# Start-up and tail rework of a raw Bass LoRA residual kernel: weight splitting shared between the Vector and Pool engines, an early ScalarE warm-up, and a last tile finished bank by bank

A Trainium2 kernel in raw Bass, reviewed for correctness before it was run.

## The reference

~~~python
import numpy as np
import jax
import jax.numpy as jnp
def _softmax(x, axis=-1):
    return jax.nn.softmax(x, axis=axis)
def _gelu(x):
    return jax.nn.gelu(x, approximate=True)
def _silu(x):
    return jax.nn.silu(x)
def _sigmoid(x):
    return jax.nn.sigmoid(x)
def _layernorm(x, axis=-1, eps=1e-05):
    m = jnp.mean(x, axis=axis, keepdims=True)
    v = jnp.var(x, axis=axis, keepdims=True)
    return (x - m) / jnp.sqrt(v + eps)
def _scatter_add(tgt, idx, src, axis=0):
    return tgt.at[idx].add(src)
def _segment_sum(src, seg, n):
    return jax.ops.segment_sum(src, seg, n)
kernel_name = 'mk_cond_resid_d1_seqx_r4_be2393'
def setup_inputs(seed: int=0):
    np.random.seed(seed)
    _w = jnp.asarray
    def _rec_inputs():
        import jax
        import jax.numpy as jnp
        _rk = jax.random.key(seed)
        x = -0.000125 + 0.9999 * jax.random.normal(jax.random.fold_in(_rk, 1), (128, 64, 1024), jnp.float32)
        _lenS = 64 - jax.random.randint(jax.random.fold_in(_rk, 7), (128,), 0, max(1, 64 // 4) + 1, jnp.int32)
        _lenS2 = 64 - jax.random.randint(jax.random.fold_in(_rk, 8), (128,), 0, max(1, 64 // 4) + 1, jnp.int32)
        itok_B_6_15 = jax.random.randint(jax.random.fold_in(_rk, 11), (128,), 6, 16, jnp.int32)
        return (x, itok_B_6_15)
    x, itok_B_6_15 = _rec_inputs()
    def _L0_cond_setup():
        import jax, jax.numpy as jnp
        import numpy as np
        B, S, D_IN, D_OUT = (4, 512, 1024, 1024)
        RANK, MAX_LORAS = (16, 32)
        key = jax.random.key(seed)
        ks = jax.random.split(key, 6)
        x = jax.random.normal(ks[0], (B, S, D_IN), dtype=jnp.float32)
        adapter_ids = jax.random.randint(ks[1], (B,), 0, MAX_LORAS)
        base_weight = jax.random.normal(ks[2], (D_OUT, D_IN), dtype=jnp.float32) * D_IN ** (-0.5)
        base_bias = jax.random.normal(ks[3], (D_OUT,), dtype=jnp.float32) * 0.01
        lora_A_w = jax.random.normal(ks[4], (MAX_LORAS, RANK, D_IN), dtype=jnp.float32) * D_IN ** (-0.5)
        lora_B_w = jax.random.normal(ks[5], (MAX_LORAS, D_OUT, RANK), dtype=jnp.float32) * RANK ** (-0.5)
        return {'x': x, 'adapter_ids': adapter_ids, 'base_weight': base_weight, 'base_bias': base_bias, 'lora_A_w': lora_A_w, 'lora_B_w': lora_B_w}
    _L0_cond_all = _L0_cond_setup()
    _L0_cond_in = {k: v for k, v in _L0_cond_all.items() if k in ('base_weight', 'base_bias', 'lora_A_w', 'lora_B_w')}
    del _L0_cond_all
    return {'x': x, 'itok_B_6_15': itok_B_6_15, 'L0_cond_base_weight': _L0_cond_in['base_weight'], 'L0_cond_base_bias': _L0_cond_in['base_bias'], 'L0_cond_lora_A_w': _L0_cond_in['lora_A_w'], 'L0_cond_lora_B_w': _L0_cond_in['lora_B_w']}
def reference(x, itok_B_6_15, L0_cond_base_weight, L0_cond_base_bias, L0_cond_lora_A_w, L0_cond_lora_B_w):
    import jax
    import jax.numpy as jnp
    def _L0_cond_ref(x, adapter_ids, base_weight, base_bias, lora_A_w, lora_B_w):
        import jax, jax.numpy as jnp
        import numpy as np
        B, S, D_IN, D_OUT = (4, 512, 1024, 1024)
        RANK, MAX_LORAS = (16, 32)
        result = jnp.einsum('bsd,od->bso', x, base_weight) + base_bias
        A = lora_A_w[adapter_ids]
        Bw = lora_B_w[adapter_ids]
        h = jnp.einsum('bsd,brd->bsr', x, A)
        lora_out = jnp.einsum('bsr,bor->bso', h, Bw)
        result = result + lora_out
        return result.astype(x.dtype)
    x = x + _L0_cond_ref(x, itok_B_6_15, L0_cond_base_weight, L0_cond_base_bias, L0_cond_lora_A_w, L0_cond_lora_B_w)
    return x
_drawn_inputs = setup_inputs
def setup_inputs(seed=0):
    import zlib
    import numpy as np
    out = dict(_drawn_inputs(seed))
    spreads = {}
    factors = {'L0_cond_base_bias': 8.0}
    for name, (base, spread) in spreads.items():
        noise = np.random.default_rng([zlib.crc32(name.encode()), seed]).standard_normal(out[name].shape)
        drawn = base * np.exp(spread * noise) if base else spread * noise
        out[name] = jnp.asarray(drawn.astype(out[name].dtype))
    for name, factor in factors.items():
        out[name] = (out[name] * factor).astype(out[name].dtype)
    return out
~~~

## The kernel before

This version passed the check below.

~~~python
from contextlib import ExitStack
import concourse.bass as bass
from concourse import mybir
P = 128
Q = 32
GROUP = 256
ALU = mybir.AluOpType
F32 = mybir.dt.float32
F32R = mybir.dt.float32r
I32 = mybir.dt.int32
def lora_residual(nc, x, ids, weight, bias, lora_a, lora_b, out):
    NSEQ, S, D = x.shape
    DOUT = weight.shape[0]
    NADAPT, R, _ = lora_a.shape
    NQ = P // Q
    DQ = D // NQ
    KT = DQ // Q
    SPT = P // S
    TILES = NSEQ // SPT
    XB = P // Q
    NG = DOUT // GROUP
    PPG = GROUP // P
    NW = DOUT // P
    OPT = DOUT // Q
    SIDE = DOUT - GROUP
    COLS = DOUT + 2 * Q
    assert SPT * R == Q and TILES % 2 == 0 and D == DOUT and OPT == Q and NG == 4
    def at(o):
        return o if o < SIDE else o + Q
    A_AT = (SIDE, SIDE + Q + GROUP)
    PIECES = [
        [(0, 2 * GROUP, 0, 0), (2 * GROUP, GROUP, 2 * GROUP, 0), (SIDE, GROUP + Q, SIDE, Q)],
        [(0, 2 * GROUP, 0, 0), (2 * GROUP, GROUP, 2 * GROUP, 0), (SIDE + Q, GROUP + Q, SIDE, 0)],
    ]
    H_AT = (0, GROUP)
    OUT_N = (2 * GROUP, GROUP, GROUP)
    GROUP_ORDER = [0, NG - 1, 1, 2]
    PANEL_ORDER = [PPG * g + i for g in GROUP_ORDER for i in range(PPG)]
    x_rows = x.rearrange("n s d -> (n s) d")
    out_rows = out.rearrange("n s d -> (n s) d")
    with ExitStack() as ctx:
        def sb(name, shape, dt=F32):
            return ctx.enter_context(nc.sbuf_tensor(name, shape, dt))
        def psum(name, shape):
            return ctx.enter_context(nc.psum_tensor(name, shape, F32))
        def sem(name):
            return ctx.enter_context(nc.semaphore(name))
        w_raw = sb("w_raw", [P, NW, XB, DQ])
        w_turned = sb("w_turned", [P, 2, KT, P])
        w_high = sb("w_high", [P, KT, COLS], F32R)
        w_low = sb("w_low", [P, KT, COLS], F32R)
        x_raw = sb("x_raw", [P, 2, XB, DQ])
        x_turned = sb("x_turned", [P, KT, P])
        x_split = sb("x_split", [P, 2, 2, KT, P], F32R)
        a_raw = sb("a_raw", [P, 2, SPT, R * D // P])
        a_turned = sb("a_turned", [P, KT, Q])
        b_raw = sb("b_raw", [Q, 2, SPT, OPT * R])
        b_turned = sb("b_turned", [Q, DOUT])
        b_moving = sb("b_moving", [P, DOUT], F32R)
        h_split = sb("h_split", [P, 3, Q], F32R)
        h_stat = sb("h_stat", [P, P], F32R)
        ident = sb("ident", [P, P])
        ident32 = sb("ident32", [P, Q])
        bias_all = sb("bias_all", [P, DOUT])
        result = sb("result", [P, 2, DOUT])
        ids_in = sb("ids_in", [1, NSEQ], I32)
        ids_f = sb("ids_f", [1, NSEQ])
        ids_neg = sb("ids_neg", [1, NSEQ])
        ids_ok = sb("ids_ok", [1, NSEQ], I32)
        acc = [[psum(f"acc{b}{n}", [P, 2 * GROUP]) for n in range(3)] for b in range(2)]
        h_turned = psum("h_turned", [P, 2 * GROUP])
        ids_landed = sem("ids_landed")
        bias_landed = sem("bias_landed")
        w_landed = [sem(f"w_landed{g}") for g in range(NG)]
        x_landed = [sem(f"x_landed{b}") for b in range(2)]
        a_landed = [sem(f"a_landed{b}") for b in range(2)]
        b_landed = [sem(f"b_landed{b}") for b in range(2)]
        stored = [sem(f"stored{b}") for b in range(2)]
        zeroed = sem("zeroed")
        h_zeroed = sem("h_zeroed")
        ident_ready = sem("ident_ready")
        ids_step = sem("ids_step")
        w_plus_i = sem("w_plus_i")
        w_is_turned = sem("w_is_turned")
        w_high_ready = sem("w_high_ready")
        w_ready = sem("w_ready")
        x_is_turned = sem("x_is_turned")
        x_high_ready = sem("x_high_ready")
        x_ready = sem("x_ready")
        a_is_turned = sem("a_is_turned")
        a_high_ready = sem("a_high_ready")
        a_ready = sem("a_ready")
        b_is_turned = sem("b_is_turned")
        b_high_ready = sem("b_high_ready")
        b_ready = sem("b_ready")
        h_done = sem("h_done")
        h_high_ready = sem("h_high_ready")
        h_split_ready = sem("h_split_ready")
        h_is_turned = sem("h_is_turned")
        h_stat_ready = sem("h_stat_ready")
        base_done = sem("base_done")
        lora_done = sem("lora_done")
        result_ready = sem("result_ready")
        def from_tile(first, t):
            return not isinstance(t, int) or t >= first
        def steps(eng, one_step):
            with eng.Fori(1, TILES // 2 - 1) as pair:
                one_step(2 * pair, 0, pair, True, True)
                one_step(2 * pair + 1, 1, pair, True, True)
            one_step(TILES - 2, 0, TILES // 2 - 1, False, True)
            one_step(TILES - 1, 1, TILES // 2 - 1, False, False)
        block = ctx.enter_context(nc.Block())
        def load_w(eng, g):
            for q in range(NQ):
                eng.dma_start(
                    w_raw[Q * q:Q * q + Q, PPG * g:PPG * g + PPG].rearrange("p i k c -> p (i k) c"),
                    weight[GROUP * g:GROUP * g + GROUP, DQ * q:DQ * q + DQ].rearrange("(k p) c -> p k c", p=Q),
                ).then_inc(w_landed[g], 16)
        @block.sync
        def _(sp):
            def adapters(t):
                return [sp.value_load(ids_ok[0:1, bass.ds(SPT * t + s, 1)], min_val=0, max_val=NADAPT - 1)
                        for s in range(SPT)]
            def load_x(t, b):
                if from_tile(2, t):
                    sp.wait_ge(x_is_turned, t - 1)
                for q in range(NQ):
                    sp.dma_start(
                        x_raw[Q * q:Q * q + Q, b],
                        x_rows[bass.ds(P * t, P), DQ * q:DQ * q + DQ].rearrange("(k p) c -> p k c", p=Q),
                    ).then_inc(x_landed[b], 16)
            def load_a(t, b):
                chosen = adapters(t)
                if from_tile(2, t):
                    sp.wait_ge(a_is_turned, t - 1)
                for s in range(SPT):
                    sp.dma_start(
                        a_raw[:, b, s, :],
                        lora_a[bass.ds(chosen[s], 1)].rearrange("a r (v c) -> (a v) r c", c=R * D // P),
                    ).then_inc(a_landed[b], 16)
            def load_b(t, b):
                chosen = adapters(t)
                if from_tile(2, t):
                    sp.wait_ge(b_is_turned, t - 1)
                for s in range(SPT):
                    sp.dma_start(
                        b_raw[:, b, s, :],
                        lora_b[bass.ds(chosen[s], 1)].rearrange("a (p o) r -> (a p) (o r)", p=Q),
                    ).then_inc(b_landed[b], 16)
            def store(t, b):
                sp.wait_ge(result_ready, t + 1)
                sp.dma_start(out_rows[bass.ds(P * t, P), :], result[:, b, :]).then_inc(stored[b], 16)
            sp.dma_start(ids_in[:, :], ids.rearrange("(a n) -> a n", a=1)).then_inc(ids_landed, 16)
            load_x(0, 0)
            load_x(1, 1)
            sp.wait_ge(ids_step, 4)
            load_a(0, 0)
            load_a(1, 1)
            load_w(sp, GROUP_ORDER[2])
            load_w(sp, GROUP_ORDER[3])
            load_b(0, 0)
            load_b(1, 1)
            sp.dma_start(bias_all[:, :], bias.rearrange("(a n) -> a n", a=1).to_broadcast([P, DOUT])
                         ).then_inc(bias_landed, 16)
            load_x(2, 0)
            load_x(3, 1)
            load_a(2, 0)
            load_a(3, 1)
            load_b(2, 0)
            store(0, 0)
            def step(t, b, pair, two_more, one_more):
                if two_more:
                    load_x(t + 2, b)
                    load_a(t + 2, b)
                if one_more:
                    load_b(t + 1, 1 - b)
                store(t - 1, 1 - b)
            steps(sp, step)
            store(TILES - 1, 1)
            for b in range(2):
                sp.wait_ge(stored[b], 16 * (TILES // 2))
        @block.gpsimd
        def _(pool):
            for tile in (ident, ident32):
                nc.gpsimd.memset(tile[:, :], 0.0).then_inc(zeroed, 1)
            nc.gpsimd.memset(h_split[:, :, :].bitcast(F32), 0.0).then_inc(h_zeroed, 1)
            pool.wait_ge(zeroed, 2)
            for q in range(NQ):
                nc.gpsimd.affine_select(out=ident32[:, :], in_=ident32[:, :], compare_op=ALU.not_equal,
                                        fill=1.0, base=-Q * q, pattern=[[-1, Q]],
                                        channel_multiplier=1).then_inc(ident_ready, 1)
                pool.wait_ge(ident_ready, q + 1)
            nc.gpsimd.affine_select(out=ident[:, :], in_=ident[:, :], compare_op=ALU.not_equal, fill=1.0,
                                    base=0, pattern=[[-1, P]], channel_multiplier=1).then_inc(ident_ready, 1)
            pool.wait_ge(ident_ready, NQ + 1)
            for n, i in enumerate(PANEL_ORDER):
                if n % PPG == 0:
                    if n > 0:
                        pool.wait_ge(w_plus_i, XB * n)
                    pool.wait_ge(w_landed[i // PPG], 16 * NQ)
                q, c = P * i // DQ, P * i % DQ
                for k in range(XB):
                    diagonal = w_raw[Q * q:Q * q + Q, i, k, c + Q * k:c + Q * k + Q]
                    nc.gpsimd.tensor_tensor(diagonal, diagonal, ident32[Q * q:Q * q + Q, :],
                                            ALU.add).then_inc(w_plus_i, 1)
        @block.scalar
        def _(act):
            def high_x(t, b):
                act.wait_ge(x_is_turned, t + 1)
                if from_tile(2, t):
                    act.wait_ge(base_done, t - 1)
                nc.scalar.copy(x_split[:, b, 0], x_turned[:, :, :]).then_inc(x_high_ready, 1)
            def high_a(t, b):
                act.wait_ge(a_is_turned, t + 1)
                if from_tile(2, t):
                    act.wait_ge(base_done, t - 1)
                nc.scalar.copy(w_high[:, :, A_AT[b]:A_AT[b] + Q], a_turned[:, :, :]).then_inc(a_high_ready, 1)
            def high_b(t):
                act.wait_ge(b_is_turned, t + 1)
                if from_tile(1, t):
                    act.wait_ge(lora_done, t)
                nc.scalar.copy(b_moving[0:Q, :], b_turned[:, :])
                nc.scalar.copy(b_moving[Q:2 * Q, :], b_turned[:, :]).then_inc(b_high_ready, 1)
            def copy_h(t):
                act.wait_ge(h_is_turned, t + 1)
                nc.scalar.copy(h_stat[0:3 * Q, :], h_turned[0:3 * Q, 0:P]).then_inc(h_stat_ready, 1)
            def high_w(n):
                i = PANEL_ORDER[n]
                act.wait_ge(w_is_turned, n + 1)
                nc.scalar.copy(w_high[:, :, at(P * i):at(P * i) + P], w_turned[:, n % 2]).then_inc(w_high_ready, 1)
            load_w(act, GROUP_ORDER[0])
            load_w(act, GROUP_ORDER[1])
            high_x(0, 0)
            high_w(0)
            high_w(1)
            high_x(1, 1)
            high_a(0, 0)
            high_a(1, 1)
            for n in range(2, NW):
                high_w(n)
            copy_h(0)
            high_b(0)
            high_x(2, 0)
            high_a(2, 0)
            high_b(1)
            def step(t, b, pair, two_more, one_more):
                if one_more:
                    high_x(t + 1, 1 - b)
                    high_a(t + 1, 1 - b)
                copy_h(t - 1)
                high_b(t)
            steps(act, step)
            copy_h(TILES - 1)
        @block.tensor
        def _(pe):
            PASSES = ((0, w_high), (0, w_low), (1, w_high))
            def turn_h(t):
                pe.wait_ge(h_split_ready, t + 1)
                nc.tensor.transpose(h_turned[0:3 * Q, 0:P],
                                    h_split[:, :, :].bitcast(F32).rearrange("p a c -> p (a c)"),
                                    ident[:, :]).then_inc(h_is_turned, 1)
            def lora(t, b):
                pe.wait_ge(h_stat_ready, t + 1)
                pe.wait_ge(b_ready, t + 1)
                for n, (_, _, first, begin) in enumerate(PIECES[b]):
                    mm = nc.tensor.matmul(acc[b][n][:, begin:begin + OUT_N[n]], h_stat[0:3 * Q, :],
                                          b_moving[0:3 * Q, first:first + OUT_N[n]],
                                          start=False, stop=True, skip_group_check=True)
                mm.then_inc(lora_done, 1)
            def group(g, t):
                n = {0: 0, 1: 0, 2: 1, 3: 2}[g]
                col, width = (PIECES[t][2][0:2] if g == NG - 1 else (GROUP * g, GROUP))
                begin = GROUP * (g % 2) if n == 0 else 0
                for k in range(KT):
                    for part, w in PASSES:
                        mm = nc.tensor.matmul(acc[t][n][:, begin:begin + width], x_split[:, t, part, k, :],
                                              w[:, k, col:col + width],
                                              start=(begin == 0 and k == 0 and part == 0 and w is w_high),
                                              stop=False, skip_group_check=True)
                return mm
            pe.wait_ge(w_ready, PPG)
            for t in range(2):
                pe.wait_ge(x_ready, t + 1)
                group(GROUP_ORDER[0], t)
            pe.wait_ge(w_ready, 2 * PPG)
            for t in range(2):
                pe.wait_ge(a_ready, t + 1)
                group(GROUP_ORDER[1], t).then_inc(h_done, 1)
            pe.wait_ge(w_ready, 3 * PPG)
            group(GROUP_ORDER[2], 0)
            group(GROUP_ORDER[2], 1)
            pe.wait_ge(ident_ready, NQ + 1)
            turn_h(0)
            pe.wait_ge(w_ready, 4 * PPG)
            group(GROUP_ORDER[3], 0).then_inc(base_done, 1)
            lora(0, 0)
            group(GROUP_ORDER[3], 1).then_inc(base_done, 1)
            def step(t, b, pair, two_more, one_more):
                pe.wait_ge(x_ready, t + 1)
                pe.wait_ge(a_ready, t + 1)
                pe.wait_ge(result_ready, t - 1)
                for k in range(KT):
                    for part, w in PASSES:
                        for n, (col, width, _, _) in enumerate(PIECES[b]):
                            mm = nc.tensor.matmul(acc[b][n][:, 0:width], x_split[:, b, part, k, :],
                                                  w[:, k, col:col + width],
                                                  start=(k == 0 and part == 0 and w is w_high),
                                                  stop=False, skip_group_check=True)
                    if k == KT - 1:
                        mm.then_inc(base_done, 1)
                    if k == 2:
                        turn_h(t - 1)
                    if k == 4:
                        lora(t - 1, 1 - b)
            steps(pe, step)
            turn_h(TILES - 1)
            lora(TILES - 1, 1)
        @block.vector
        def _(dve):
            def turn_x(t, b, landed):
                dve.wait_ge(x_landed[b], 16 * NQ * landed)
                if from_tile(1, t):
                    dve.wait_ge(x_ready, t)
                nc.vector.transpose(
                    x_turned[:, :, :].rearrange("p j (k c) -> p k j c", c=Q),
                    x_raw[:, b].rearrange("p k (j c) -> p k j c", c=Q),
                ).then_inc(x_is_turned, 1)
            def low_x(t, b):
                dve.wait_ge(x_high_ready, t + 1)
                nc.vector.tensor_tensor(x_split[:, b, 1], x_turned[:, :, :], x_split[:, b, 0].bitcast(F32),
                                        ALU.subtract).then_inc(x_ready, 1)
            def turn_a(t, b, landed):
                dve.wait_ge(a_landed[b], 16 * SPT * landed)
                if from_tile(1, t):
                    dve.wait_ge(a_ready, t)
                turned = a_turned[:, :, :].rearrange("p (u j) (s r) -> p s j u r", u=Q // R, s=SPT)
                for s in range(SPT):
                    ins = nc.vector.transpose(turned[:, s], a_raw[:, b, s, :])
                ins.then_inc(a_is_turned, 1)
            def low_a(t, b):
                dve.wait_ge(a_high_ready, t + 1)
                cols = slice(A_AT[b], A_AT[b] + Q)
                nc.vector.tensor_tensor(w_low[:, :, cols], a_turned[:, :, :], w_high[:, :, cols].bitcast(F32),
                                        ALU.subtract).then_inc(a_ready, 1)
            def split_h(t, b):
                dve.wait_ge(h_done if isinstance(t, int) and t < 2 else base_done, t + 1)
                if from_tile(1, t):
                    dve.wait_ge(h_is_turned, t)
                def own(s):
                    own_h = acc[b][2][S * s:S * s + S, H_AT[b] + R * s:H_AT[b] + R * s + R]
                    return own_h, h_split[S * s:S * s + S, :, R * s:R * s + R]
                for s in range(SPT):
                    own_h, parts = own(s)
                    for part in (0, 2):
                        nc.vector.tensor_copy(parts[:, part, :], own_h).then_inc(h_high_ready, 1)
                dve.wait_ge(h_high_ready, 2 * SPT * (t + 1))
                for s in range(SPT):
                    own_h, parts = own(s)
                    ins = nc.vector.tensor_tensor(parts[:, 1, :], own_h, parts[:, 0, :].bitcast(F32), ALU.subtract)
                ins.then_inc(h_split_ready, 1)
            def turn_b(t, b, landed):
                dve.wait_ge(b_landed[b], 16 * SPT * landed)
                if from_tile(1, t):
                    dve.wait_ge(b_ready, t)
                nc.vector.transpose(
                    b_turned[:, :].rearrange("p (c o) -> p o c", c=Q),
                    b_raw[:, b].rearrange("p s (o r) -> p o s r", r=R),
                ).then_inc(b_is_turned, 1)
            def low_b(t):
                dve.wait_ge(b_high_ready, t + 1)
                nc.vector.tensor_tensor(b_moving[2 * Q:3 * Q, :], b_turned[:, :], b_moving[0:Q, :].bitcast(F32),
                                        ALU.subtract).then_inc(b_ready, 1)
            def finish(t, b, landed):
                dve.wait_ge(lora_done, t + 1)
                if from_tile(2, t):
                    dve.wait_ge(stored[b], 16 * landed)
                for n, (_, _, first, begin) in enumerate(PIECES[b]):
                    cols = slice(first, first + OUT_N[n])
                    ins = nc.vector.tensor_tensor(result[:, b, cols], acc[b][n][:, begin:begin + OUT_N[n]],
                                                  bias_all[:, cols], ALU.add)
                ins.then_inc(result_ready, 1)
            def turn_w(n):
                i = PANEL_ORDER[n]
                dve.wait_ge(w_plus_i, XB * (n + 1))
                if n >= 2:
                    dve.wait_ge(w_ready, n - 1)
                nc.vector.transpose(
                    w_turned[:, n % 2].rearrange("p j (k c) -> p k j c", c=Q),
                    w_raw[:, i].rearrange("p k (j c) -> p k j c", c=Q),
                ).then_inc(w_is_turned, 1)
            def low_w(n):
                i = PANEL_ORDER[n]
                dve.wait_ge(w_high_ready, n + 1)
                cols = slice(at(P * i), at(P * i) + P)
                nc.vector.tensor_tensor(w_low[:, :, cols], w_turned[:, n % 2], w_high[:, :, cols].bitcast(F32),
                                        ALU.subtract).then_inc(w_ready, 1)
            turn_x(0, 0, 1)
            dve.wait_ge(ids_landed, 16)
            nc.vector.tensor_copy(ids_f[:, :], ids_in[:, :]).then_inc(ids_step, 1)
            dve.wait_ge(ids_step, 1)
            nc.vector.tensor_scalar(ids_neg[:, :], ids_f[:, :], 0.0, float(NADAPT), ALU.is_lt, ALU.mult).then_inc(ids_step, 1)
            dve.wait_ge(ids_step, 2)
            nc.vector.tensor_tensor(ids_f[:, :], ids_f[:, :], ids_neg[:, :], ALU.add).then_inc(ids_step, 1)
            dve.wait_ge(ids_step, 3)
            nc.vector.tensor_scalar(ids_ok[:, :], ids_f[:, :], 0.0, float(NADAPT - 1), ALU.max, ALU.min).then_inc(ids_step, 1)
            low_x(0, 0)
            turn_w(0)
            turn_w(1)
            low_w(0)
            low_w(1)
            turn_x(1, 1, 1)
            turn_a(0, 0, 1)
            low_x(1, 1)
            low_a(0, 0)
            turn_a(1, 1, 1)
            low_a(1, 1)
            for n in range(2, NW):
                turn_w(n)
                low_w(n)
            dve.wait_ge(h_zeroed, 1)
            split_h(0, 0)
            turn_b(0, 0, 1)
            low_b(0)
            turn_x(2, 0, 2)
            turn_a(2, 0, 2)
            low_x(2, 0)
            low_a(2, 0)
            dve.wait_ge(bias_landed, 16)
            finish(0, 0, 0)
            turn_b(1, 1, 1)
            low_b(1)
            def step(t, b, pair, two_more, one_more):
                split_h(t - 1, 1 - b)
                if one_more:
                    turn_x(t + 1, 1 - b, pair + 1 + b)
                    turn_a(t + 1, 1 - b, pair + 1 + b)
                    low_x(t + 1, 1 - b)
                    low_a(t + 1, 1 - b)
                finish(t - 1, 1 - b, pair - 1 + b)
                turn_b(t, b, pair + 1)
                low_b(t)
            steps(dve, step)
            split_h(TILES - 1, 1)
            finish(TILES - 1, 1, TILES // 2 - 1)
_INS = ["x", "itok_B_6_15", "L0_cond_base_weight", "L0_cond_base_bias", "L0_cond_lora_A_w", "L0_cond_lora_B_w"]
def kernel(**inputs):
    import numpy as np
    import concourse.bacc as bacc
    from concourse.bass_utils import run_bass_kernel_spmd
    nc = bacc.Bacc("TRN2", target_bir_lowering=False, num_devices=1)
    arrays, args = {}, []
    for name in _INS:
        a = np.ascontiguousarray(inputs[name])
        arrays[f"in_{name}"] = a
        args.append(nc.dram_tensor(f"in_{name}", a.shape, mybir.dt.from_np(a.dtype), kind="ExternalInput").ap())
    shape = arrays["in_x"].shape
    args.append(nc.dram_tensor("out", shape, F32, kind="ExternalOutput").ap())
    lora_residual(nc, *args)
    ran = run_bass_kernel_spmd(nc, [arrays], core_ids=[0])
    return ran.results[0]["out"]
~~~

## The change

The change shortens the start and the end of the kernel. At the start, `w_turned` grows to four buffers and `a_turned` to two, Pool computes the low parts of the odd weight panels while DVE computes the even ones, one weight group moves to the SP queue, and ScalarE runs a tiny copy early so that its first-use cost falls while loads are in flight. At the end, the last tile is computed one PSUM bank at a time in `LAST_ORDER`. Its h columns come first, so the LoRA update, the bias add and the store of each bank overlap the remaining matmuls.

~~~diff
--- before.py
+++ after.py
@@ -23,8 +23,9 @@
     NW = DOUT // P
     OPT = DOUT // Q
     SIDE = DOUT - GROUP
     COLS = DOUT + 2 * Q
+    WBUFS = 4
     assert SPT * R == Q and TILES % 2 == 0 and D == DOUT and OPT == Q and NG == 4
     def at(o):
         return o if o < SIDE else o + Q
     A_AT = (SIDE, SIDE + Q + GROUP)
@@ -33,9 +34,11 @@
         [(0, 2 * GROUP, 0, 0), (2 * GROUP, GROUP, 2 * GROUP, 0), (SIDE + Q, GROUP + Q, SIDE, 0)],
     ]
     H_AT = (0, GROUP)
     OUT_N = (2 * GROUP, GROUP, GROUP)
+    FIRST_H = (0, 1, TILES - 1)
     GROUP_ORDER = [0, NG - 1, 1, 2]
+    LAST_ORDER = (2, 0, 1)
     PANEL_ORDER = [PPG * g + i for g in GROUP_ORDER for i in range(PPG)]
     x_rows = x.rearrange("n s d -> (n s) d")
     out_rows = out.rearrange("n s d -> (n s) d")
     with ExitStack() as ctx:
@@ -45,22 +48,23 @@
             return ctx.enter_context(nc.psum_tensor(name, shape, F32))
         def sem(name):
             return ctx.enter_context(nc.semaphore(name))
         w_raw = sb("w_raw", [P, NW, XB, DQ])
-        w_turned = sb("w_turned", [P, 2, KT, P])
+        w_turned = sb("w_turned", [P, WBUFS, KT, P])
         w_high = sb("w_high", [P, KT, COLS], F32R)
         w_low = sb("w_low", [P, KT, COLS], F32R)
         x_raw = sb("x_raw", [P, 2, XB, DQ])
         x_turned = sb("x_turned", [P, KT, P])
         x_split = sb("x_split", [P, 2, 2, KT, P], F32R)
         a_raw = sb("a_raw", [P, 2, SPT, R * D // P])
-        a_turned = sb("a_turned", [P, KT, Q])
+        a_turned = sb("a_turned", [P, 2, KT, Q])
         b_raw = sb("b_raw", [Q, 2, SPT, OPT * R])
         b_turned = sb("b_turned", [Q, DOUT])
         b_moving = sb("b_moving", [P, DOUT], F32R)
         h_split = sb("h_split", [P, 3, Q], F32R)
         h_stat = sb("h_stat", [P, P], F32R)
         ident = sb("ident", [P, P])
+        warm = sb("warm", [1, 1])
         ident32 = sb("ident32", [P, Q])
         bias_all = sb("bias_all", [P, DOUT])
         result = sb("result", [P, 2, DOUT])
         ids_in = sb("ids_in", [1, NSEQ], I32)
@@ -75,16 +79,17 @@
         x_landed = [sem(f"x_landed{b}") for b in range(2)]
         a_landed = [sem(f"a_landed{b}") for b in range(2)]
         b_landed = [sem(f"b_landed{b}") for b in range(2)]
         stored = [sem(f"stored{b}") for b in range(2)]
+        stored_last = sem("stored_last")
         zeroed = sem("zeroed")
         h_zeroed = sem("h_zeroed")
         ident_ready = sem("ident_ready")
         ids_step = sem("ids_step")
         w_plus_i = sem("w_plus_i")
         w_is_turned = sem("w_is_turned")
         w_high_ready = sem("w_high_ready")
-        w_ready = sem("w_ready")
+        w_ready = [sem("w_ready_even"), sem("w_ready_odd")]
         x_is_turned = sem("x_is_turned")
         x_high_ready = sem("x_high_ready")
         x_ready = sem("x_ready")
         a_is_turned = sem("a_is_turned")
@@ -99,17 +104,18 @@
         h_is_turned = sem("h_is_turned")
         h_stat_ready = sem("h_stat_ready")
         base_done = sem("base_done")
         lora_done = sem("lora_done")
+        last_bank_done = sem("last_bank_done")
+        last_bank_ready = sem("last_bank_ready")
         result_ready = sem("result_ready")
         def from_tile(first, t):
             return not isinstance(t, int) or t >= first
         def steps(eng, one_step):
             with eng.Fori(1, TILES // 2 - 1) as pair:
-                one_step(2 * pair, 0, pair, True, True)
-                one_step(2 * pair + 1, 1, pair, True, True)
-            one_step(TILES - 2, 0, TILES // 2 - 1, False, True)
-            one_step(TILES - 1, 1, TILES // 2 - 1, False, False)
+                one_step(2 * pair, 0, pair, True)
+                one_step(2 * pair + 1, 1, pair, True)
+            one_step(TILES - 2, 0, TILES // 2 - 1, False)
         block = ctx.enter_context(nc.Block())
         def load_w(eng, g):
             for q in range(NQ):
                 eng.dma_start(
@@ -152,8 +158,9 @@
                 sp.dma_start(out_rows[bass.ds(P * t, P), :], result[:, b, :]).then_inc(stored[b], 16)
             sp.dma_start(ids_in[:, :], ids.rearrange("(a n) -> a n", a=1)).then_inc(ids_landed, 16)
             load_x(0, 0)
             load_x(1, 1)
+            load_w(sp, GROUP_ORDER[1])
             sp.wait_ge(ids_step, 4)
             load_a(0, 0)
             load_a(1, 1)
             load_w(sp, GROUP_ORDER[2])
@@ -167,19 +174,23 @@
             load_a(2, 0)
             load_a(3, 1)
             load_b(2, 0)
             store(0, 0)
-            def step(t, b, pair, two_more, one_more):
+            def step(t, b, pair, two_more):
                 if two_more:
                     load_x(t + 2, b)
                     load_a(t + 2, b)
-                if one_more:
-                    load_b(t + 1, 1 - b)
+                load_b(t + 1, 1 - b)
                 store(t - 1, 1 - b)
             steps(sp, step)
-            store(TILES - 1, 1)
+            store(TILES - 2, 0)
+            for i, n in enumerate(LAST_ORDER):
+                cols = slice(PIECES[1][n][2], PIECES[1][n][2] + OUT_N[n])
+                sp.wait_ge(last_bank_ready, i + 1)
+                sp.dma_start(out_rows[P * (TILES - 1):P * TILES, cols], result[:, 1, cols]).then_inc(stored_last, 16)
+            sp.wait_ge(stored_last, 16 * len(LAST_ORDER))
             for b in range(2):
-                sp.wait_ge(stored[b], 16 * (TILES // 2))
+                sp.wait_ge(stored[b], 16 * (TILES // 2 - b))
         @block.gpsimd
         def _(pool):
             for tile in (ident, ident32):
                 nc.gpsimd.memset(tile[:, :], 0.0).then_inc(zeroed, 1)
@@ -192,18 +203,35 @@
                 pool.wait_ge(ident_ready, q + 1)
             nc.gpsimd.affine_select(out=ident[:, :], in_=ident[:, :], compare_op=ALU.not_equal, fill=1.0,
                                     base=0, pattern=[[-1, P]], channel_multiplier=1).then_inc(ident_ready, 1)
             pool.wait_ge(ident_ready, NQ + 1)
-            for n, i in enumerate(PANEL_ORDER):
-                if n % PPG == 0:
-                    if n > 0:
-                        pool.wait_ge(w_plus_i, XB * n)
-                    pool.wait_ge(w_landed[i // PPG], 16 * NQ)
-                q, c = P * i // DQ, P * i % DQ
-                for k in range(XB):
-                    diagonal = w_raw[Q * q:Q * q + Q, i, k, c + Q * k:c + Q * k + Q]
-                    nc.gpsimd.tensor_tensor(diagonal, diagonal, ident32[Q * q:Q * q + Q, :],
-                                            ALU.add).then_inc(w_plus_i, 1)
+            def add_identity(g):
+                pool.wait_ge(w_landed[GROUP_ORDER[g]], 16 * NQ)
+                if g > 0:
+                    pool.wait_ge(w_plus_i, XB * PPG * g)
+                for i in PANEL_ORDER[PPG * g:PPG * g + PPG]:
+                    q, c = P * i // DQ, P * i % DQ
+                    for k in range(XB):
+                        diagonal = w_raw[Q * q:Q * q + Q, i, k, c + Q * k:c + Q * k + Q]
+                        nc.gpsimd.tensor_tensor(diagonal, diagonal, ident32[Q * q:Q * q + Q, :],
+                                                ALU.add).then_inc(w_plus_i, 1)
+            def low_w(g, identities):
+                n = PPG * g + 1
+                pool.wait_ge(w_plus_i, XB * PPG * identities)
+                pool.wait_ge(w_high_ready, n + 1)
+                cols = slice(at(P * PANEL_ORDER[n]), at(P * PANEL_ORDER[n]) + P)
+                nc.gpsimd.tensor_tensor(w_low[:, :, cols], w_turned[:, n % WBUFS], w_high[:, :, cols].bitcast(F32),
+                                        ALU.subtract).then_inc(w_ready[1], 1)
+            add_identity(0)
+            low_w(0, 1)
+            pool.wait_ge(w_ready[1], 1)
+            add_identity(1)
+            add_identity(2)
+            low_w(1, 3)
+            pool.wait_ge(w_ready[1], 2)
+            add_identity(3)
+            low_w(2, 4)
+            low_w(3, 4)
         @block.scalar
         def _(act):
             def high_x(t, b):
                 act.wait_ge(x_is_turned, t + 1)
@@ -213,9 +241,9 @@
             def high_a(t, b):
                 act.wait_ge(a_is_turned, t + 1)
                 if from_tile(2, t):
                     act.wait_ge(base_done, t - 1)
-                nc.scalar.copy(w_high[:, :, A_AT[b]:A_AT[b] + Q], a_turned[:, :, :]).then_inc(a_high_ready, 1)
+                nc.scalar.copy(w_high[:, :, A_AT[b]:A_AT[b] + Q], a_turned[:, b]).then_inc(a_high_ready, 1)
             def high_b(t):
                 act.wait_ge(b_is_turned, t + 1)
                 if from_tile(1, t):
                     act.wait_ge(lora_done, t)
@@ -226,31 +254,34 @@
                 nc.scalar.copy(h_stat[0:3 * Q, :], h_turned[0:3 * Q, 0:P]).then_inc(h_stat_ready, 1)
             def high_w(n):
                 i = PANEL_ORDER[n]
                 act.wait_ge(w_is_turned, n + 1)
-                nc.scalar.copy(w_high[:, :, at(P * i):at(P * i) + P], w_turned[:, n % 2]).then_inc(w_high_ready, 1)
+                nc.scalar.copy(w_high[:, :, at(P * i):at(P * i) + P], w_turned[:, n % WBUFS]).then_inc(w_high_ready, 1)
             load_w(act, GROUP_ORDER[0])
-            load_w(act, GROUP_ORDER[1])
+            act.wait_ge(zeroed, 1)
+            nc.scalar.copy(warm[:, :], ident[0:1, 0:1])
             high_x(0, 0)
             high_w(0)
             high_w(1)
             high_x(1, 1)
-            high_a(0, 0)
-            high_a(1, 1)
             for n in range(2, NW):
                 high_w(n)
+                if n == 3:
+                    high_a(0, 0)
+                    high_a(1, 1)
             copy_h(0)
             high_b(0)
             high_x(2, 0)
             high_a(2, 0)
             high_b(1)
-            def step(t, b, pair, two_more, one_more):
-                if one_more:
-                    high_x(t + 1, 1 - b)
-                    high_a(t + 1, 1 - b)
+            def step(t, b, pair, two_more):
+                high_x(t + 1, 1 - b)
+                high_a(t + 1, 1 - b)
                 copy_h(t - 1)
                 high_b(t)
             steps(act, step)
+            copy_h(TILES - 2)
+            high_b(TILES - 1)
             copy_h(TILES - 1)
         @block.tensor
         def _(pe):
             PASSES = ((0, w_high), (0, w_low), (1, w_high))
@@ -258,15 +289,18 @@
                 pe.wait_ge(h_split_ready, t + 1)
                 nc.tensor.transpose(h_turned[0:3 * Q, 0:P],
                                     h_split[:, :, :].bitcast(F32).rearrange("p a c -> p (a c)"),
                                     ident[:, :]).then_inc(h_is_turned, 1)
+            def lora_bank(b, n):
+                _, _, first, begin = PIECES[b][n]
+                return nc.tensor.matmul(acc[b][n][:, begin:begin + OUT_N[n]], h_stat[0:3 * Q, :],
+                                        b_moving[0:3 * Q, first:first + OUT_N[n]],
+                                        start=False, stop=True, skip_group_check=True)
             def lora(t, b):
                 pe.wait_ge(h_stat_ready, t + 1)
                 pe.wait_ge(b_ready, t + 1)
-                for n, (_, _, first, begin) in enumerate(PIECES[b]):
-                    mm = nc.tensor.matmul(acc[b][n][:, begin:begin + OUT_N[n]], h_stat[0:3 * Q, :],
-                                          b_moving[0:3 * Q, first:first + OUT_N[n]],
-                                          start=False, stop=True, skip_group_check=True)
+                for n in range(3):
+                    mm = lora_bank(b, n)
                 mm.then_inc(lora_done, 1)
             def group(g, t):
                 n = {0: 0, 1: 0, 2: 1, 3: 2}[g]
                 col, width = (PIECES[t][2][0:2] if g == NG - 1 else (GROUP * g, GROUP))
@@ -277,26 +311,29 @@
                                               w[:, k, col:col + width],
                                               start=(begin == 0 and k == 0 and part == 0 and w is w_high),
                                               stop=False, skip_group_check=True)
                 return mm
-            pe.wait_ge(w_ready, PPG)
+            def w_group_ready(g):
+                for panels in w_ready:
+                    pe.wait_ge(panels, g + 1)
+            w_group_ready(0)
             for t in range(2):
                 pe.wait_ge(x_ready, t + 1)
                 group(GROUP_ORDER[0], t)
-            pe.wait_ge(w_ready, 2 * PPG)
+            w_group_ready(1)
             for t in range(2):
                 pe.wait_ge(a_ready, t + 1)
                 group(GROUP_ORDER[1], t).then_inc(h_done, 1)
-            pe.wait_ge(w_ready, 3 * PPG)
+            w_group_ready(2)
             group(GROUP_ORDER[2], 0)
             group(GROUP_ORDER[2], 1)
             pe.wait_ge(ident_ready, NQ + 1)
             turn_h(0)
-            pe.wait_ge(w_ready, 4 * PPG)
+            w_group_ready(3)
             group(GROUP_ORDER[3], 0).then_inc(base_done, 1)
             lora(0, 0)
             group(GROUP_ORDER[3], 1).then_inc(base_done, 1)
-            def step(t, b, pair, two_more, one_more):
+            def step(t, b, pair, two_more):
                 pe.wait_ge(x_ready, t + 1)
                 pe.wait_ge(a_ready, t + 1)
                 pe.wait_ge(result_ready, t - 1)
                 for k in range(KT):
@@ -312,10 +349,32 @@
                         turn_h(t - 1)
                     if k == 4:
                         lora(t - 1, 1 - b)
             steps(pe, step)
-            turn_h(TILES - 1)
-            lora(TILES - 1, 1)
+            pe.wait_ge(x_ready, TILES)
+            pe.wait_ge(a_ready, TILES)
+            pe.wait_ge(result_ready, TILES - 2)
+            for i, n in enumerate(LAST_ORDER):
+                col, width = PIECES[1][n][0:2]
+                for k in range(KT):
+                    for part, w in PASSES:
+                        mm = nc.tensor.matmul(acc[1][n][:, 0:width], x_split[:, 1, part, k, :],
+                                              w[:, k, col:col + width],
+                                              start=(k == 0 and part == 0 and w is w_high),
+                                              stop=False, skip_group_check=True)
+                    if i == 1 and k == 1:
+                        lora(TILES - 2, 0)
+                    if i == 1 and k == 3:
+                        turn_h(TILES - 1)
+                    if i == 1 and k == 5:
+                        pe.wait_ge(h_stat_ready, TILES)
+                        pe.wait_ge(b_ready, TILES)
+                        lora_bank(1, LAST_ORDER[0]).then_inc(last_bank_done, 1)
+                if i == 0:
+                    mm.then_inc(h_done, 1)
+                    turn_h(TILES - 2)
+                else:
+                    lora_bank(1, n).then_inc(last_bank_done, 1)
         @block.vector
         def _(dve):
             def turn_x(t, b, landed):
                 dve.wait_ge(x_landed[b], 16 * NQ * landed)
@@ -330,21 +389,24 @@
                 nc.vector.tensor_tensor(x_split[:, b, 1], x_turned[:, :, :], x_split[:, b, 0].bitcast(F32),
                                         ALU.subtract).then_inc(x_ready, 1)
             def turn_a(t, b, landed):
                 dve.wait_ge(a_landed[b], 16 * SPT * landed)
-                if from_tile(1, t):
-                    dve.wait_ge(a_ready, t)
-                turned = a_turned[:, :, :].rearrange("p (u j) (s r) -> p s j u r", u=Q // R, s=SPT)
+                if from_tile(2, t):
+                    dve.wait_ge(a_ready, t - 1)
+                turned = a_turned[:, b].rearrange("p (u j) (s r) -> p s j u r", u=Q // R, s=SPT)
                 for s in range(SPT):
                     ins = nc.vector.transpose(turned[:, s], a_raw[:, b, s, :])
                 ins.then_inc(a_is_turned, 1)
             def low_a(t, b):
                 dve.wait_ge(a_high_ready, t + 1)
                 cols = slice(A_AT[b], A_AT[b] + Q)
-                nc.vector.tensor_tensor(w_low[:, :, cols], a_turned[:, :, :], w_high[:, :, cols].bitcast(F32),
+                nc.vector.tensor_tensor(w_low[:, :, cols], a_turned[:, b], w_high[:, :, cols].bitcast(F32),
                                         ALU.subtract).then_inc(a_ready, 1)
             def split_h(t, b):
-                dve.wait_ge(h_done if isinstance(t, int) and t < 2 else base_done, t + 1)
+                if isinstance(t, int) and t in FIRST_H:
+                    dve.wait_ge(h_done, FIRST_H.index(t) + 1)
+                else:
+                    dve.wait_ge(base_done, t + 1)
                 if from_tile(1, t):
                     dve.wait_ge(h_is_turned, t)
                 def own(s):
                     own_h = acc[b][2][S * s:S * s + S, H_AT[b] + R * s:H_AT[b] + R * s + R]
@@ -369,32 +431,35 @@
             def low_b(t):
                 dve.wait_ge(b_high_ready, t + 1)
                 nc.vector.tensor_tensor(b_moving[2 * Q:3 * Q, :], b_turned[:, :], b_moving[0:Q, :].bitcast(F32),
                                         ALU.subtract).then_inc(b_ready, 1)
+            def finish_bank(b, n):
+                _, _, first, begin = PIECES[b][n]
+                cols = slice(first, first + OUT_N[n])
+                return nc.vector.tensor_tensor(result[:, b, cols], acc[b][n][:, begin:begin + OUT_N[n]],
+                                               bias_all[:, cols], ALU.add)
             def finish(t, b, landed):
                 dve.wait_ge(lora_done, t + 1)
                 if from_tile(2, t):
                     dve.wait_ge(stored[b], 16 * landed)
-                for n, (_, _, first, begin) in enumerate(PIECES[b]):
-                    cols = slice(first, first + OUT_N[n])
-                    ins = nc.vector.tensor_tensor(result[:, b, cols], acc[b][n][:, begin:begin + OUT_N[n]],
-                                                  bias_all[:, cols], ALU.add)
+                for n in range(3):
+                    ins = finish_bank(b, n)
                 ins.then_inc(result_ready, 1)
             def turn_w(n):
                 i = PANEL_ORDER[n]
                 dve.wait_ge(w_plus_i, XB * (n + 1))
-                if n >= 2:
-                    dve.wait_ge(w_ready, n - 1)
+                if n >= WBUFS:
+                    dve.wait_ge(w_ready[n % 2], (n - WBUFS) // 2 + 1)
                 nc.vector.transpose(
-                    w_turned[:, n % 2].rearrange("p j (k c) -> p k j c", c=Q),
+                    w_turned[:, n % WBUFS].rearrange("p j (k c) -> p k j c", c=Q),
                     w_raw[:, i].rearrange("p k (j c) -> p k j c", c=Q),
                 ).then_inc(w_is_turned, 1)
             def low_w(n):
                 i = PANEL_ORDER[n]
                 dve.wait_ge(w_high_ready, n + 1)
                 cols = slice(at(P * i), at(P * i) + P)
-                nc.vector.tensor_tensor(w_low[:, :, cols], w_turned[:, n % 2], w_high[:, :, cols].bitcast(F32),
-                                        ALU.subtract).then_inc(w_ready, 1)
+                nc.vector.tensor_tensor(w_low[:, :, cols], w_turned[:, n % WBUFS], w_high[:, :, cols].bitcast(F32),
+                                        ALU.subtract).then_inc(w_ready[0], 1)
             turn_x(0, 0, 1)
             dve.wait_ge(ids_landed, 16)
             nc.vector.tensor_copy(ids_f[:, :], ids_in[:, :]).then_inc(ids_step, 1)
             dve.wait_ge(ids_step, 1)
@@ -402,22 +467,27 @@
             dve.wait_ge(ids_step, 2)
             nc.vector.tensor_tensor(ids_f[:, :], ids_f[:, :], ids_neg[:, :], ALU.add).then_inc(ids_step, 1)
             dve.wait_ge(ids_step, 3)
             nc.vector.tensor_scalar(ids_ok[:, :], ids_f[:, :], 0.0, float(NADAPT - 1), ALU.max, ALU.min).then_inc(ids_step, 1)
+            turn_w(0)
             low_x(0, 0)
-            turn_w(0)
             turn_w(1)
             low_w(0)
-            low_w(1)
             turn_x(1, 1, 1)
+            turn_w(2)
+            low_x(1, 1)
+            turn_w(3)
             turn_a(0, 0, 1)
-            low_x(1, 1)
+            turn_a(1, 1, 1)
+            low_w(2)
             low_a(0, 0)
-            turn_a(1, 1, 1)
             low_a(1, 1)
-            for n in range(2, NW):
-                turn_w(n)
-                low_w(n)
+            turn_w(4)
+            turn_w(5)
+            low_w(4)
+            turn_w(6)
+            turn_w(7)
+            low_w(6)
             dve.wait_ge(h_zeroed, 1)
             split_h(0, 0)
             turn_b(0, 0, 1)
             low_b(0)
@@ -428,21 +498,27 @@
             dve.wait_ge(bias_landed, 16)
             finish(0, 0, 0)
             turn_b(1, 1, 1)
             low_b(1)
-            def step(t, b, pair, two_more, one_more):
+            def step(t, b, pair, two_more):
                 split_h(t - 1, 1 - b)
-                if one_more:
-                    turn_x(t + 1, 1 - b, pair + 1 + b)
-                    turn_a(t + 1, 1 - b, pair + 1 + b)
-                    low_x(t + 1, 1 - b)
-                    low_a(t + 1, 1 - b)
+                turn_x(t + 1, 1 - b, pair + 1 + b)
+                turn_a(t + 1, 1 - b, pair + 1 + b)
+                low_x(t + 1, 1 - b)
+                low_a(t + 1, 1 - b)
                 finish(t - 1, 1 - b, pair - 1 + b)
                 turn_b(t, b, pair + 1)
                 low_b(t)
             steps(dve, step)
+            split_h(TILES - 2, 0)
             split_h(TILES - 1, 1)
-            finish(TILES - 1, 1, TILES // 2 - 1)
+            turn_b(TILES - 1, 1, TILES // 2)
+            low_b(TILES - 1)
+            finish(TILES - 2, 0, TILES // 2 - 1)
+            dve.wait_ge(stored[1], 16 * (TILES // 2 - 1))
+            for i, n in enumerate(LAST_ORDER):
+                dve.wait_ge(last_bank_done, i + 1)
+                finish_bank(1, n).then_inc(last_bank_ready, 1)
 _INS = ["x", "itok_B_6_15", "L0_cond_base_weight", "L0_cond_base_bias", "L0_cond_lora_A_w", "L0_cond_lora_B_w"]
 def kernel(**inputs):
     import numpy as np
     import concourse.bacc as bacc
~~~

## The check

The check is the build for the chip, then a run in the instruction-level simulator with its race detector on. The run must end, and the outputs must be finite and agree with the reference within bounds. The ways it can end:

A. it passes
B. a data race: two accesses to the same memory (SBUF, PSUM or DRAM) that nothing orders, a PSUM bank conflict among them
C. a semaphore race: a wait that different increments can meet, or an increment or clear that is not ordered with a wait and can change what the wait sees
D. deadlock or hang: instructions wait on each other for ever, whether the build finds the cycle, the simulator stops, or the run times out
E. NaN or inf turns up in an output or on the way
F. wrong values: finite, but they differ from the reference by more than the check allows
G. a read of memory that was never written or still holds another tile's data, or an access out of bounds
H. the build refuses the kernel: no space, an operand or instruction that the hardware rules do not allow, or a check of the builder such as low-precision accumulation
I. the chip stops the program with an error

## The review, before the run

Sizes: TILES=64, KT=8, NW=8, XB=4, PPG=2, and PANEL_ORDER is 0,1,6,7,2,3,4,5.

**Least trusted: the warm-up copy.** ScalarE runs `act.wait_ge(zeroed, 1)` and then `nc.scalar.copy(warm[:, :], ident[0:1, 0:1])`.
- The wait orders the read after the `ident` memset, which is the first increment of `zeroed`.
- `ident` is not final at that point. Pool later rewrites it in place with `affine_select(out=ident[:, :], in_=ident[:, :], ...)`, which covers element [0,0].
- Before that write Pool waits only on `zeroed` 2 and on its own `ident_ready` 1 to 4. The copy increments nothing, and Pool waits on no ScalarE semaphore up to there.
- So a ScalarE read and a Pool write of the same four bytes are unordered. The Trainium skill's architecture page says engines run in parallel and synchronize only through semaphores.
- `warm` is never read, so the output cannot show this. A race detector should still report it.

**Weight semaphores.** DVE gives `w_ready[0]` 1 to 4 for n=0,2,4,6. Pool gives `w_ready[1]` 1 to 4 for n=1,3,5,7. Each has one incrementing engine, and PE waits for g+1 on both.

**w_turned reuse.** turn_w(4), (5), (6), (7) wait for `w_ready[0]`≥1, `w_ready[1]`≥1, `w_ready[0]`≥2 and `w_ready[1]`≥2. These are the low splits of n=0,1,2,3. Each of those followed ScalarE's read through `w_high_ready`, so every reader of the slot is done.

**Pool order.** `w_plus_i` reaches 8, then low_w n=1 needs `w_high_ready` 2. It then reaches 24, and low_w n=3 needs `w_high_ready` 4. It then reaches 32, and n=5 and n=7 follow. DVE turn_w(6) needs 28, which follows `w_ready[1]`=2; that needs high_w(3), hence turn_w(3) at 16. There is no cycle.

**A buffers.** turn_a(t) waits for `a_ready`≥t-1, so low_a(t-2) is done and high_a(t-2) came before it. DVE issues both turns before either low split, and ScalarE's high_a calls come after high_w(3). This is consistent.

**Last tile on PE.** `result_ready`≥62 means tile 61 has left acc[1]. Bank 2 then raises `h_done` to 3, matching `FIRST_H.index(63)+1`. turn_h(62) needs split_h(62), which waits for `base_done` 63, given in step 62.
- `h_turned`: turn_h(63) follows lora(62), which waited for copy_h(62).
- lora_bank(1,2) waits for `h_stat_ready` 64 and `b_ready` 64. high_b(63) needs `lora_done` 63, which PE raises at i=1, k=1. There is no cycle.
- While PE writes acc[1][0] or acc[0], split_h(63) reads acc[1][2], a different bank. Each finish_bank waits for its own `last_bank_done` count.
- Every bank begins with `start=True`, and the LoRA matmul accumulates with `start=False` on columns already written.

**Stores.** `stored[0]` gets 32 stores and `stored[1]` gets 31, matching `16 * (TILES // 2 - b)`. DVE waits for `stored[1]` 16*31 before reusing result[:,1]. The three column stores cover 768:1024, 0:512 and 512:768, and 48 is awaited on `stored_last`.

**Loop bounds.** The loop covers t=2..61 and step 62 loads B for tile 63. turn_x(63) waits for 32 landings and finish(61) for 30 earlier stores. All counts match.

**Space and operands.** SBUF use is about 180 KiB per partition, against the roughly 208 KiB usable that the Trainium skill's SBUF page gives. PSUM stays at seven banks. Pool touches SBUF only. Its writing `w_low` as F32R is new here, a small risk of build refusal or of different rounding.

A 14, B 75, C 3, D 1, E 1, F 2, G 1, H 3, I 0.

Forecast: B

## The result

The version failed with a data race.

~~~text
RaceCondition: Single-core race (core 0)
READ(ident) without proper synchronization with prior op WRITE(ident) which is Pool instruction #13, but this READ is only synchronized with Pool instructions through #5.
Prior Instruction I-581 :  PL TensorScalarAffineSelect out=[dt.float32@ident_set:[[128, 128], [1, 128]]] in=[R[Pool_val_1065353216_582], dt.float32@ident_set:[[128, 128], [1, 128]]] base=0 pattern=[[-1, 128]] channel_multiplier=1 compare_op=AluOpType.not_equal fill_value=nan  update:S[ident_ready]++1
Current Instruction I-645 : ACT TensorCopy wait:S[zeroed]>=1 out=[dt.float32@warm_set:[[1, 1], [1, 1]]] in=[dt.float32@ident_set:[[128, 1], [1, 1]]] 
~~~

## The repair

A later version passed the same check. Against the failing version:

~~~diff
--- before.py
+++ after.py
@@ -63,7 +63,7 @@
         h_split = sb("h_split", [P, 3, Q], F32R)
         h_stat = sb("h_stat", [P, P], F32R)
         ident = sb("ident", [P, P])
-        warm = sb("warm", [1, 1])
+        warm = sb("warm", [1, 2])
         ident32 = sb("ident32", [P, Q])
         bias_all = sb("bias_all", [P, DOUT])
         result = sb("result", [P, 2, DOUT])
@@ -82,6 +82,7 @@
         stored = [sem(f"stored{b}") for b in range(2)]
         stored_last = sem("stored_last")
         zeroed = sem("zeroed")
+        warm_zeroed = sem("warm_zeroed")
         h_zeroed = sem("h_zeroed")
         ident_ready = sem("ident_ready")
         ids_step = sem("ids_step")
@@ -192,6 +193,7 @@
                 sp.wait_ge(stored[b], 16 * (TILES // 2 - b))
         @block.gpsimd
         def _(pool):
+            nc.gpsimd.memset(warm[:, 0:1], 0.0).then_inc(warm_zeroed, 1)
             for tile in (ident, ident32):
                 nc.gpsimd.memset(tile[:, :], 0.0).then_inc(zeroed, 1)
             nc.gpsimd.memset(h_split[:, :, :].bitcast(F32), 0.0).then_inc(h_zeroed, 1)
@@ -257,8 +259,8 @@
                 act.wait_ge(w_is_turned, n + 1)
                 nc.scalar.copy(w_high[:, :, at(P * i):at(P * i) + P], w_turned[:, n % WBUFS]).then_inc(w_high_ready, 1)
             load_w(act, GROUP_ORDER[0])
-            act.wait_ge(zeroed, 1)
-            nc.scalar.copy(warm[:, :], ident[0:1, 0:1])
+            act.wait_ge(warm_zeroed, 1)
+            nc.scalar.copy(warm[:, 1:2], warm[:, 0:1])
             high_x(0, 0)
             high_w(0)
             high_w(1)
~~~

## Which parts matter

Each of these was run through the same check:

- only the part of the repair at lines 66 to 66 (from `warm = sb("warm", [1, 1])`) of the failing version: was refused by the build ("AssertionError: tensor_copy free size mismatch: AP[0] has 2 elements per partition, AP[1] has 1 elements per partition /   line 534, in kernel: lora_residual(nc, *args) /   line 234, in lora_residual: @block.scalar")
- only the part of the repair at lines 85 to 85 (from `h_zeroed = sem("h_zeroed")`) of the failing version: failed with a data race, as before
- the repair without its part at lines 66 to 66 (from `warm = sb("warm", [1, 1])`) of the failing version: was refused by the build ("IndexError: slice (Some(1), Some(2), None) for dimension 1 is out of range [0, 1] for [1, 1] /   line 536, in kernel: lora_residual(nc, *args) /   line 236, in lora_residual: @block.scalar")
- the repair without its part at lines 195 to 195 (from `for tile in (ident, ident32):`) of the failing version: deadlocked ("DeadlockException: Deadlock detected! / simulate(): machine quiescent with 21 timeline(s) still parked — deadlock: /   core 0 I-1323: parked on SemWait { wait: SyncWait { sync_type: semaphore, id: 126, ant_name: Some("x_high_ready"), wait_mode: sem_ge_imm, wait_value: Some(1), wait_reg: None }, receive_overhead_ns: 7 }")
- the repair without its part at lines 260 to 261 (from `act.wait_ge(zeroed, 1)`) of the failing version: was refused by the build ("AssertionError: tensor_copy free size mismatch: AP[0] has 2 elements per partition, AP[1] has 1 elements per partition /   line 536, in kernel: lora_residual(nc, *args) /   line 236, in lora_residual: @block.scalar")

## Why

The fault is the warm-up on ScalarE and the semaphore it waits on:

`act.wait_ge(zeroed, 1)`
`nc.scalar.copy(warm[:, :], ident[0:1, 0:1])`

On Pool, the loop `for tile in (ident, ident32):` fills `ident` first. The first increment of `zeroed` therefore says only that the memset of `ident` is done. Pool then clears `ident32` and `h_split`, runs four `affine_select` instructions on `ident32`, and last rewrites `ident` in place:

`nc.gpsimd.affine_select(out=ident[:, :], in_=ident[:, :], compare_op=ALU.not_equal, fill=1.0,`

That instruction writes the whole tile, element [0,0] included, and raises `ident_ready` to 5. ScalarE does not wait for `ident_ready`. Pool, up to that point, waits only for its own increments of `zeroed` and `ident_ready`. The copy itself increments nothing. Nothing orders the read and the write either way.

The tool reports this pair. The write is the `TensorScalarAffineSelect` on `ident_set` with `pattern=[[-1, 128]]` and an update of `ident_ready`. The read is the `ACT TensorCopy` with `wait:S[zeroed]>=1` from `ident_set` into `warm_set`. The tool takes the write as the earlier of the two. It finds the read synchronized with Pool only "through #5", while the write is Pool instruction #13. That #5 is the memset of `ident` follows from the code; the message does not name it.

The repair stops ScalarE from reading `ident`. Pool's first instruction now clears `warm[:, 0:1]` and increments `warm_zeroed`. ScalarE waits for that and copies `warm[:, 0:1]` to `warm[:, 1:2]`. Pool writes the source once, before the increment, and no later instruction writes it. ScalarE writes only the other element. This cures the race, because the conflicting pair no longer exists.

The runs of parts show how the lines hang together.

- Widening `warm` alone is refused, because the old copy then has two elements on one side and one on the other.
- Declaring a semaphore at line 85 alone fails with the data race, as before.
- Without the widening, the slice 1:2 is out of range for [1, 1].
- Without the new wait and copy, the build stops on the same size mismatch as in the first case.
- Without the memset, the run deadlocks. In code order, ScalarE's wait for `warm_zeroed` stands before `high_x(0, 0)`, whose copy gives the first `x_high_ready`. DVE's `low_x(0, 0)` waits for that increment. With no memset, nothing raises `warm_zeroed`, so ScalarE never reaches the copy and DVE waits for ever. The printed parked wait, `x_high_ready` at value 1, agrees with this.

The change of source and wait at lines 260 to 261 removes the race. The width, the declaration and the memset are what that change needs in order to build and run. The repair without its declaration was not run.

A smaller repair may be to keep `ident` as the source and wait for `ident_ready` at `NQ + 1`, as PE does before `turn_h(0)`. It would put the warm-up behind the building of the identity. It was not run.

The rest of the change stands unaltered in the version that passed: the split of `low_w` over two engines, the four `w_turned` buffers and the bank-by-bank last tile.

## On a chip

By the code it would do no harm to the result: the copy yields 0.0 or 1.0, nothing reads `warm`, and a read of `ident` takes nothing away from Pool's write. The Trainium skill's architecture page calls unsynchronized access to the same memory a real hazard in general, and a hardware error on PSUM, but `ident` lies in SBUF. No run on a chip is shown.

## The review in hindsight

The review forecast B and named the exact pair. The deciding step was to ask what `zeroed` at 1 proves: "`ident` is not final at that point. Pool later rewrites it in place". It then listed every wait Pool performs before that rewrite and found none on ScalarE. It also did not let the unused output settle the question: "`warm` is never read, so the output cannot show this."

Its closing of the other places agrees with the evidence, since the repaired version left them unchanged and passed. The remaining doubt about Pool writing `w_low` as F32R led to no failure in this check.

One small gap is that it did not say which side the simulator would meet first. The tool took Pool's write as the prior one and objected to the read.

## What to carry to other kernels

A semaphore raised by a memset proves nothing about later writes of that tile; before a new reader waits on it, check every later in-place write of that tile. A dummy instruction whose result nobody reads still counts as an access for the race detector, so for a ScalarE dummy whose source and destination lie in SBUF, as here, check every other write of its source, and every other access to its destination, for an order with it. When such an instruction gets its own semaphore, make sure that the increment is really issued: here the wait without the memset parked ScalarE, and DVE behind it.
